# A change to a kernel

A Trainium2 kernel in Tile. Each change is traced through the code before it is run; then its result is given, and at the end why.

## The inputs

From the reference program:

~~~python
kernel_name = 'mk_gnn_resnorm_d1_gnn_r8_5393a1'
~~~

The reference program's inputs, by name, type and shape:

~~~text
x: float32 [6250, 128]
src: int32 [206250]
dst: int32 [206250]
edge_attr_32: float32 [206250, 32]
edge_attr_32_n2: float32 [206250, 32]
edge_weight: float32 [206250]
L0_gnn_rad_W1: float32 [32, 128]
L0_gnn_rad_b1: float32 [128]
L0_gnn_rad_W2: float32 [128, 128]
L0_gnn_rad_b2: float32 [128]
L0_gnn_sph_W1: float32 [32, 128]
L0_gnn_sph_b1: float32 [128]
L0_gnn_sph_W2: float32 [128, 128]
L0_gnn_sph_b2: float32 [128]
L0_gnn_Wq: float32 [128, 128]
L0_gnn_Wk: float32 [128, 128]
L0_gnn_Wv: float32 [128, 128]
~~~

## The kernel

This version passes the check below.

~~~python
import math
from contextlib import ExitStack
import numpy as np
import concourse.bass as bass
import concourse.tile as tile
from concourse import mybir
from concourse.bass import ds
from concourse.masks import make_identity
from concourse._compat import with_exitstack
F32 = mybir.dt.float32
BF16 = mybir.dt.bfloat16
U8 = mybir.dt.uint8
I32 = mybir.dt.int32
AF = mybir.ActivationFunctionType
OP = mybir.AluOpType
AX = mybir.AxisListType
PSUM = bass.MemoryType.PSUM
DRAM = bass.MemoryType.DRAM
SP = mybir.EngineType.SP
ACT = mybir.EngineType.Activation
WAIT = mybir.DependencyInfo(mybir.DependencyClass.Sync, mybir.DependencyReason.DATA)
P = 128
N = 6250
D = 128
HEADS = 8
HD = D // HEADS
R = 32
E = 206250
GT = 16
QT = 4
NQ = GT // QT
NG = math.ceil(E / (P * GT))
NT = NG * GT
EG = P * GT
EQ = P * QT
QUADS = math.ceil(E / EQ)
PAIRS = math.ceil(NG / 2)
NB = math.ceil(N / P)
NBC = 7
ROWS = (NB + 1) * P
W = 32
LB = 4
ROW_BYTES = 2 * D * 4
XQ = 8
SOON = 24
MSGS = 10
ACTS = 8
RING = 16
XU = 4
WRITE_LAG = 3
READY_LAG = 2
MAGIC = float(0x5f3759df)
CHECK = 20
XL = 3
X_FREE = 2
X_OLD = 10
FEATS_OLD = 5
NEIGHBORS = 16.0
EPS = 1e-5
SCALE = 1.0 / (math.sqrt(HD) * NEIGHBORS)
@with_exitstack
def gnn_kernel(ctx, tc, x, src, dst, weight, edges, rad_W1, rad_b1, rad_W2, rad_b2,
               sph_W1, sph_b1, sph_W2, sph_b2, Wq, Wk, Wv, out):
    nc = tc.nc
    const = ctx.enter_context(tc.tile_pool(name="const", bufs=1))
    dram = ctx.enter_context(tc.tile_pool(name="dram", bufs=1, space=DRAM))
    kv_tab = dram.tile([NB * P, 2 * D], F32, name="kv_tab")
    rel_lin = dram.tile([2, PAIRS, GT, P], BF16, name="rel_lin")
    rel_pair = dram.tile([PAIRS, NQ, NQ, 2, EQ], BF16, name="rel_pair")
    acc = dram.tile([ROWS, D], F32, name="acc")
    wkv = const.tile([P, 2 * D], F32, name="wkv")
    wq = const.tile([P, D], F32, name="wq")
    dst_i = const.tile([P, NT], I32, name="dst_i")
    src_i = const.tile([P, NT], I32, name="src_i")
    src_x = const.tile([P, math.ceil(XQ / NQ) * GT], I32, name="src_x")
    src_s = const.tile([P, SOON * QT], I32, name="src_s")
    scale = const.tile([P, NT], F32, name="scale")
    w1 = const.tile([P, D], F32, name="w1")
    w2 = const.tile([P, 2, D], F32, name="w2")
    b1 = const.tile([P, 2], F32, name="b1")
    b2 = const.tile([P, 2], F32, name="b2")
    bsum = const.tile([P, 1], F32, name="bsum")
    brow = const.tile([P, QT, D], BF16, name="brow")
    onesb = const.tile([P, P], BF16, name="onesb")
    ident = const.tile([P, P], F32, name="ident")
    col = const.tile([P, P], F32, name="col")
    row = const.tile([P, 1], F32, name="row")
    roww = const.tile([P, 1], F32, name="roww")
    ones = const.tile([P, P], F32, name="ones")
    eps = const.tile([P, 1], F32, name="eps")
    rel = const.tile([P, NT], F32, name="rel")
    gb_i = const.tile([1, NG], I32, name="gb_i")
    off = const.tile([P, NG, NQ], F32, name="off")
    rowq = const.tile([P, NG], F32, name="rowq")
    rowp = const.tile([P, NG], F32, name="rowp")
    gb = const.tile([P, NG], F32, name="gb")
    step = const.tile([P, NG - 1], F32, name="step")
    ends = const.tile([P, 8], F32, name="ends")
    general = const.tile([1, 1], I32, name="general")
    gp = ctx.enter_context(tc.tile_pool(name="group", bufs=2))
    ep = ctx.enter_context(tc.tile_pool(name="edge", bufs=2))
    acts = [ep.tile([P, EQ], F32, name=f"act_{n}", bufs=1) for n in range(ACTS)]
    aux = ctx.enter_context(tc.tile_pool(name="aux", bufs=1, space=PSUM))
    side = aux.tile([P, QT * P], F32, name="side")
    colp, rowwp = side[:, :P], side[:, P:P + 1]
    alphas = side[:, P + 1:P + 1 + QT * HEADS].rearrange("p (t h) -> p t h", h=HEADS)
    def quad_of(name, bufs, width=D):
        return ep.tile([P, QT, width], F32, name=name, bufs=bufs)
    def gather(o, table, index):
        return nc.gpsimd.indirect_dma_start(
            out=o, out_offset=None, in_=table,
            in_offset=bass.IndirectOffsetOnAxis(ap=index, axis=0))
    order = [g * NQ + j for g in range(NG) for j in (0, 2, 1, 3) if g * NQ + j < QUADS]
    kv_sems = [tc.alloc_semaphore(f"kv_{n}") for n in range(RING + 1)]
    kv_count = [0] * (RING + 1)
    kv_done = {}
    r_of = {}
    feats_of, relb_of, act_of, kv_of, hot_of, hotT_of, x_of, q_of, msg_of = ({} for _ in range(9))
    po_of, part_of, to_of, tot_of, xT_of, y0_of, kq_of, pick_of, pq_of, pw_of = ({} for _ in range(10))
    def gathers(q, *marks):
        kv = quad_of("kv", RING, 2 * D)
        at = len(kv_done) % RING
        for t in range(QT):
            last = (q, t) == (order[-1], QT - 1)
            n = RING if last else at
            index = src_s if q < SOON else src_i
            o = gather(kv[:, t, :], kv_tab, index[:, q * QT + t:q * QT + t + 1])
            tc.no_tile_sem_insts.add(o.ins.name)
            tc.add_to_no_dep_group("kv_last" if last else f"kv_{q}", o.ins)
            o.then_inc(kv_sems[n], 16)
            kv_count[n] += 16
            if t < len(marks) and marks[t] is not None:
                tc.add_manual_dep(o.ins, marks[t].ins.name, WAIT, reason="no gather ahead of TensorE")
        kv_of[q] = kv
        kv_done[q] = kv_sems[at], kv_count[at]
    def pair_of(u):
        return range(2 * u, min(2 * u + 2, NG))
    def load_feats(u, mark=None):
        pair = pair_of(u)
        feats = gp.tile([P, 2, EG // 2], F32, name="feats")
        for g in pair:
            feats_of[g] = feats[:, g - pair[0], :]
        o = nc.sync.dma_start(feats[:, :len(pair), :],
                              edges[pair[0]:pair[-1] + 1].rearrange("g p e -> p g e"))
        if mark is not None:
            tc.add_manual_dep(o.ins, mark.ins.name, WAIT, reason="one signal of TensorE a quad")
    def quads_in(g):
        return min(NQ, QUADS - g * NQ)
    def load_rel(u, pool, bufs):
        pair = pair_of(u)
        n = len(pair) * EQ
        relb = pool.tile([P, 2 * EQ], BF16, name="relb", bufs=bufs)
        for g in pair:
            relb_of[g] = relb[:, (g - pair[0]) * EQ:(g - pair[0] + 1) * EQ]
        r = rel_pair[u].rearrange("j n h e -> (j n) (h e)")[:, :n]
        nc.sync.dma_start(relb[:, :n], r[:, None, :].to_broadcast([NQ * NQ, W // NQ, n]))
    made = []
    def pick(g):
        n = quads_in(g)
        pick_of[g] = gp.tile([P, NQ, W], F32, name="pick")
        nc.vector.tensor_tensor(
            pick_of[g][:, :n, :], colp[:, None, :W].to_broadcast([P, n, W]),
            off[:, g, :n, None].to_broadcast([P, n, W]), op=OP.is_equal)
    def turn_q(g, pt):
        n = quads_in(g)
        o = nc.tensor.matmul(pt[:, :n * W], x_of[g], pick_of[g][:, :n, :], start=True, stop=True)
        for m in made:
            tc.declare_no_dep(o.ins, m.ins, reason="VectorE has read it")
        xT_of[g] = gp.tile([P, P], F32, name="xT")
        return lambda: nc.scalar.activation(xT_of[g][:, :n * W], pt[:, :n * W], AF.Copy)
    def make_q(g, pt):
        n = quads_in(g) * W
        nc.tensor.matmul(pt[:n, :D], xT_of[g][:, :n], wq, start=True, stop=True)
        q_of[g] = gp.tile([P, D], F32, name="q")
        return lambda: nc.scalar.activation(q_of[g][:n, :], pt[:n, :D], AF.Copy, scale=SCALE)
    def one_hots_T(g):
        hotT_of[g] = gp.tile([P, EQ], F32, name="hotT")
        nc.vector.tensor_tensor(hotT_of[g], relb_of[g], rowwp.to_broadcast([P, EQ]),
                                op=OP.is_equal)
    def one_hots(g):
        hot_of[g] = gp.tile([P, GT, W], F32, name="hot", bufs=3)
        nc.vector.tensor_tensor(
            hot_of[g], rel[:, g * GT:(g + 1) * GT, None].to_broadcast([P, GT, W]),
            colp[:, None, :W].to_broadcast([P, GT, W]), op=OP.is_equal)
    def rows_from(table, at):
        return table.bitcast(U8).rearrange("n b -> (n b)")[ds(at, P * D * 4)].rearrange(
            "(p b) -> p b", p=P)
    def load_x(g, mark=None):
        if g not in r_of:
            n = min(XU, NG - g)
            rows = nc.values_load_multi_w_load_instructions(
                gb_i[:1, g:g + n], engines=(SP,), min_val=0, max_val=(N - P) * D * 4,
                skip_runtime_bounds_check_because="the table is clamped to it")[1]
            r_of.update(zip(range(g, g + n), rows))
        x_of[g] = gp.tile([P, D], F32, name="x", bufs=XL + 4)
        o = nc.sync.dma_start(x_of[g].bitcast(U8), rows_from(x, r_of[g]))
        if mark is not None:
            tc.add_manual_dep(o.ins, mark.ins.name, WAIT, reason="one signal of TensorE a quad")
    manual = ctx.enter_context(ExitStack())
    manual.enter_context(tc.manual_schedule())
    nc.sync.dma_start(src_x, src[:, :math.ceil(XQ / NQ) * GT])
    nc.scalar.dma_start(wkv[:, :D], Wk)
    nc.scalar.dma_start(wkv[:, D:], Wv)
    nc.scalar.dma_start(wq, Wq)
    make_identity(nc, ident)
    nc.gpsimd.iota(col, pattern=[[1, P]], base=0, channel_multiplier=0,
                   allow_small_or_imprecise_dtypes=True)
    nc.gpsimd.iota(row, pattern=[[1, 1]], base=0, channel_multiplier=1,
                   allow_small_or_imprecise_dtypes=True)
    nc.vector.memset(ones, 1.0)
    nc.vector.memset(eps, EPS)
    lit = const.tile([P, 1], F32, name="lit")
    nc.scalar.activation(lit, eps, AF.Silu)
    nc.vector.memset(ends, 0.0)
    nc.vector.memset(onesb, 1.0)
    with tc.tile_pool(name="nodes", bufs=1) as nodes, \
            tc.tile_pool(name="nodes_ps", bufs=2, space=PSUM) as nps:
        chunks = [(c, min(QT, NB - c)) for c in range(0, NB, QT)]
        quads_x = order[:XQ]
        xs_of, mark_of = {}, {}
        smalls = []
        for i, (w, b, bb) in enumerate(((rad_W2, rad_b1, rad_b2), (sph_W2, sph_b1, sph_b2))):
            smalls += [(w2[:, i, :], w), (b1[:, i:i + 1], b[:, None]), (b2[:, i:i + 1], bb[:, None])]
        for i, w in enumerate((rad_W1, sph_W1, rad_W1, sph_W1)):
            smalls.append((w1[i * R:(i + 1) * R, :], w))
        def load_nodes(k):
            c, n = chunks[k]
            xs = acts[k % ACTS].rearrange("p (t d) -> p t d", d=D)
            xs_of[k] = xs
            full = min(n, N // P - c)
            if full > 0:
                nc.sync.dma_start(xs[:, :full, :],
                                  x[c * P:(c + full) * P, :].rearrange("(p n) d -> p n d", p=P))
            if full < n:
                nc.vector.memset(xs[:, full, :], 0.0)
                nc.sync.dma_start(xs[:N - (c + full) * P, full, :], x[(c + full) * P:, :])
        def gather_x(q, mark=None):
            xs_of[q, "x"] = xs = quad_of("msg", MSGS)
            for t in range(QT):
                o = gather(xs[:, t, :], x, src_x[:, q * QT + t:q * QT + t + 1])
                if mark is not None:
                    tc.add_manual_dep(o.ins, mark.ins.name, WAIT, reason="TensorE is in time")
        def turn(k, n):
            pt = nps.tile([P, QT, P], F32, name="pt", bufs=3)
            for i in range(n):
                nc.tensor.transpose(pt[:, i, :], xs_of[k][:, i, :], ident)
            xT_of[k] = nodes.tile([P, QT, P], F32, name="xT", bufs=4)
            nc.scalar.activation(xT_of[k][:, :n, :], pt[:, :n, :], AF.Copy)
        def k_and_v(k, n):
            kvs = quad_of("kv", RING, 2 * D)
            for h in range(0, n, 2):
                m = min(2, n - h)
                pk = nps.tile([P, 2, 2 * D], F32, name="pk", bufs=3)
                for i in range(m):
                    mark_of[k] = nc.tensor.matmul(pk[:, i, :], xT_of[k][:, h + i, :], wkv,
                                                  start=True, stop=True)
                nc.vector.tensor_copy(kvs[:, h:h + m, :], pk[:, :m, :])
            return kvs
        def store(k, kvs):
            c, n = chunks[k]
            nc.sync.dma_start(kv_tab[c * P:(c + n) * P, :].rearrange("(p n) d -> p n d", p=P),
                              kvs[:, :n, :])
        qbs = []
        relT = nodes.tile([P, math.ceil(NT / P), P], BF16, name="relT")
        df = rel[:1, :NG * NQ]
        b_in = nodes.tile([P, 2, D], F32, name="b_in")
        b_left = nodes.tile([P, D], F32, name="b_left")
        b_part = nodes.tile([P, D], BF16, name="b_part")
        b_all = nodes.tile([P, D], F32, name="b_all")
        b_row = nodes.tile([P, 3], F32, name="b_row")
        for i, b in enumerate((rad_b2, sph_b2)):
            smalls.append((b_in[:, i, :], b[None, :].to_broadcast([P, D])))
        def bias_rows():
            nc.vector.tensor_tensor(b_left, b_in[:, 0, :], b_in[:, 1, :], op=OP.add)
            for i in range(3):
                nc.vector.tensor_copy(b_part, b_left)
                nc.vector.tensor_scalar(b_row[:, i:i + 1], roww, float(i), None, op0=OP.is_equal)
                if i == 0:
                    nc.vector.tensor_scalar(b_all, b_part, b_row[:, 0:1], None, op0=OP.mult)
                else:
                    nc.vector.scalar_tensor_tensor(b_all, b_part, b_row[:, i:i + 1], b_all,
                                                   op0=OP.mult, op1=OP.add)
                if i < 2:
                    nc.vector.tensor_tensor(b_left, b_left, b_part, op=OP.subtract)
            nc.vector.tensor_copy(brow, b_all[:, None, :].to_broadcast([P, QT, D]))
        def firsts():
            nc.vector.tensor_copy(df, dst_i[:1, ::QT])
        def starts():
            pq = nps.tile([P, NG * NQ], F32, name="pb", bufs=1)
            nc.tensor.matmul(pq, ones[:1, :], df, start=True, stop=True)
            nc.vector.tensor_scalar(pq, pq, float(N - W), 0.0, op0=OP.min, op1=OP.max)
            qbs.append(pq.rearrange("p (g j) -> p g j", j=NQ))
        def receivers(part):
            g = slice(part * NG // 4, (part + 1) * NG // 4)
            t = slice(g.start * GT, g.stop * GT)
            relv, dstv = (v[:, t].rearrange("p (g j t) -> p g j t", j=NQ, t=QT) for v in (rel, dst_i))
            nc.vector.tensor_tensor(
                relv, dstv, qbs[0][:, g, :, None].to_broadcast([P, g.stop - g.start, NQ, QT]),
                op=OP.subtract)
        def tables():
            qb = qbs[0]
            nc.vector.tensor_scalar(gb, qb[:, :, 0], float(N - P), None, op0=OP.min)
            nc.vector.tensor_scalar(gb_i, gb[:1], float(D * 4), None, op0=OP.mult)
            load_x(0)
            for j in range(NQ):
                b = slice(j * W, (j + 1) * W)
                nc.vector.tensor_scalar(roww[b, :], row[b, :], float(j * W), None, op0=OP.subtract)
                nc.vector.tensor_tensor(rowq[b], qb[b, :, j], gb[b], op=OP.subtract)
            nc.vector.tensor_scalar(rowq, rowq, roww, None, op0=OP.add)
            nc.vector.scalar_tensor_tensor(off, gb[:, :, None].to_broadcast([P, NG, NQ]), row, qb,
                                           op0=OP.add, op1=OP.subtract)
            nc.vector.tensor_copy(rowwp, roww)
            nc.vector.tensor_copy(colp, col)
        def steps():
            nc.vector.tensor_tensor(step, gb[:, 1:], gb[:, :NG - 1], op=OP.subtract)
            nc.vector.tensor_scalar(rowp[:, 1:], step, -1.0, row, op0=OP.mult, op1=OP.add)
            nc.vector.memset(rowp[:, :1], -1.0)
        def turn_rel(t):
            n = min(P, NT - t)
            pt = nps.tile([P, QT, P], F32, name="pt", bufs=3)
            nc.tensor.transpose(pt[:n, 0, :], rel[:, t:t + n], ident)
            nc.scalar.activation(relT[:n, t // P, :], pt[:n, 0, :], AF.Copy)
        def store_rel(c, d):
            ends_at = [min(d, (NG + 1 - h) // 2) for h in range(2)]
            for u in range(c, min(c + NQ, d)):
                for h, e in enumerate(ends_at):
                    p, n = u % NQ * 2 * GT + h * GT, len(range(u, e, NQ))
                    nc.sync.dma_start(
                        rel_lin[h, u:e:NQ].rearrange("n m e -> m n e"),
                        relT[p:p + GT, u // NQ:u // NQ + n, :])
            for h, e in enumerate(ends_at):
                r = rel_lin[h].rearrange("u (j t) e -> (u j) (t e)", t=QT)
                m = e - (e - c) % NQ
                for x, y in ((c, m), (m, e)):
                    if x < y:
                        nc.sync.dma_start(
                            rel_pair[x:y, :, :, h, :].rearrange("u j n e -> (u j) n e"),
                            r[x * NQ:y * NQ, None, :].to_broadcast([(y - x) * NQ, NQ, EQ]))
        def first_rel():
            turn_rel(0)
            store_rel(0, 1)
        AHEAD = RING - 2
        beside = {3: [firsts], 4: [starts], 5: [lambda: receivers(0)], 6: [tables],
                  7: [first_rel], 11: [steps]}
        q0 = []
        def first_q(f):
            q0.append(nps.tile([P, NG * NQ], F32, name="pb", bufs=1)[:, :P])
            f(0, q0[-1])()
        n = len(chunks)
        beside.update({n + 1: [lambda: pick(0)], n + 2: [lambda: first_q(turn_q), lambda: one_hots_T(0)],
                       n + 3: [lambda: one_hots(0)], n + 4: [lambda: first_q(make_q)], n + 5: [bias_rows]})
        for part in range(1, 4):
            beside.setdefault(7 + part, []).append(lambda part=part: receivers(part))
        behind = {2 * j: quads_x[j + X_FREE] for j in range(XQ - X_FREE)}
        for q in quads_x[:X_FREE]:
            gather_x(q)
        warm = nps.tile([P, NG * NQ], F32, name="pb", bufs=1)
        for _ in range(12):
            nc.tensor.transpose(warm[:, :P], ident, ident)
        for k in range(8):
            load_nodes(k)
            if k == 5:
                nc.sync.dma_start(dst_i, dst)
        work = [(k, n) for k, (c, n) in enumerate(chunks)] + [((q, "x"), QT) for q in quads_x]
        turn(*work[0])
        turn(*work[1])
        for i, (k, n) in enumerate(work):
            if i + 2 < len(work):
                turn(*work[i + 2])
            kvs = k_and_v(k, n)
            for o, w in smalls[i:i + 1]:
                nc.scalar.dma_start(o, w)
            if i in behind:
                gather_x(behind[i], mark_of[k])
            if i >= len(chunks):
                kv_of[k[0]] = kvs
                a, b = ((j - len(chunks)) * (math.ceil(NT / P) - 1) // XQ for j in (i, i + 1))
                for t in range(a + 1, b + 1):
                    turn_rel(t * P)
                for f in beside.get(i, []):
                    f()
                continue
            store(k, kvs)
            if k + 8 < len(chunks):
                load_nodes(k + 8)
            if k == 4:
                nc.sync.dma_start(src_s, src[:, :SOON * QT])
            for f in beside.get(k, []):
                f()
            if i == len(chunks) - 1:
                load_rel(0, gp, 1)
                load_feats(0)
                for g in range(1, XL):
                    load_x(g)
                load_feats(1)
                nc.sync.dma_start(scale, weight)
                nc.sync.dma_start(src_i, src)
        for n, q in enumerate(order[XQ:AHEAD - 1]):
            gathers(q, mark_of[quads_x[n + 2 + (n > 1)], "x"] if n else None)
        nc.vector.tensor_tensor(bsum, b2[:, 0:1], b2[:, 1:2], op=OP.add)
        store_rel(1, PAIRS)
    with tc.tile_pool(name="ps", bufs=1, space=PSUM) as pp, tc.tile_pool(name="loop", bufs=1) as lp:
        turns = [side[:, n * P:(n + 1) * P] for n in (2, 3)]
        def next_part():
            turns.append(turns.pop(0))
            return turns[-1]
        def hidden_of(q, i):
            g, j = divmod(q, NQ)
            r0, c0 = 2 * R * (j // 2) + i * R, EQ * (j % 2)
            act_of[q, i] = pp.tile([P, EQ], F32, name="ph", bufs=3)
            return nc.tensor.matmul(act_of[q, i], w1[r0:r0 + R, :],
                                    feats_of[g][r0:r0 + R, c0:c0 + EQ], start=True, stop=True)
        def biases(q):
            f = (q % NQ ^ 1) * W
            pw = pp.tile([P, EQ], F32, name="pw", bufs=2)
            nc.tensor.matmul(pw, onesb[f:f + 3, :], brow[f:f + 3].rearrange("p t d -> p (t d)"),
                             start=True, stop=False)
            pw_of[q] = pw.rearrange("p (t d) -> p t d", d=D)
        def q_at_edges(q):
            g, j = divmod(q, NQ)
            b = slice(j * W, (j + 1) * W)
            pq_of[q] = pp.tile([P, QT, D], F32, name="pq")
            made.clear()
            for t in range(QT):
                if t == QT // 2:
                    biases(q)
                o = nc.tensor.matmul(pq_of[q][:, t, :], hotT_of[g][b, t * P:(t + 1) * P],
                                     q_of[g][b, :], start=True, stop=True)
                made.append(o)
            return o
        def after(o, mark, reason="one signal of TensorE a quad"):
            tc.add_manual_dep(o.ins, mark.ins.name, WAIT, reason=reason)
        def first_layers(q):
            return [hidden_of(q, i) for i in range(2)][-1]
        silu_by = []
        def silus(q, mark, between=None):
            for i in range(2):
                act = acts[len(silu_by) % ACTS]
                o = nc.scalar.activation(act, act_of[q, i], AF.Silu, bias=b1[:, i:i + 1])
                if len(silu_by) >= ACTS:
                    tc.declare_no_dep(o.ins, silu_by[-ACTS].ins, reason="TensorE has read it")
                silu_by.append(o)
                if i == 0:
                    after(o, mark)
                act_of[q, i] = act
                if i == 0 and between:
                    between()
        def weigh(q):
            pw = pw_of[q]
            for t in range(QT):
                for i in range(2):
                    o = nc.tensor.matmul(pw[:, t, :], act_of[q, i][:, t * P:(t + 1) * P], w2[:, i, :],
                                         start=False, stop=(t == QT - 1 and i == 1))
                if t == QT // 2 - 1:
                    half = o
            return half, o
        def multiply(q, mark=None, t=slice(0, QT)):
            if t.start == 0:
                kq_of[q] = quad_of("kq", 3)
            waits = [(f"kv_{q}", kv_done[q])] if t.start == 0 and q in kv_done else []
            if q == order[-1] and t.stop == QT:
                waits.append(("kv_last", (kv_sems[RING], kv_count[RING])))
            for group, done in waits:
                o = nc.vector.wait_ge(*done)
                tc.declare_fence(o.ins, group=group)
            o = nc.vector.tensor_tensor(kq_of[q][:, t, :], pq_of[q][:, t, :], kv_of[q][:, t, :D],
                                        op=OP.mult)
            if mark is not None:
                after(o, mark)
        def scores(q, t=slice(0, QT), weighted=True):
            n = t.stop - t.start
            m = kq_of[q][:, t, :]
            nc.vector.tensor_tensor(m, pw_of[q][:, t, :], m, op=OP.mult)
            alpha = alphas[:, t, :]
            nc.vector.tensor_reduce(alpha, m.rearrange("p t (h e) -> p t h e", e=HD), AX.X, OP.add)
            if not weighted:
                return alpha
            nc.vector.tensor_tensor(
                alpha, alpha,
                scale[:, q * QT + t.start:q * QT + t.stop, None].to_broadcast([P, n, HEADS]),
                op=OP.mult)
            return alpha
        def messages(q, alpha, t=slice(0, QT)):
            if t.start == 0:
                msg_of[q] = quad_of("msg", MSGS)
            nc.vector.tensor_tensor(
                msg_of[q][:, t, :].rearrange("p t (h e) -> p t h e", e=HD),
                kv_of[q][:, t, D:].rearrange("p t (h e) -> p t h e", e=HD),
                alpha[:, :, :, None].to_broadcast([P, t.stop - t.start, HEADS, HD]), op=OP.mult)
        def sum_quads(g, t, j=None):
            if g not in po_of:
                po_of[g] = pp.tile([P, D], F32, name="po")
            for j in range(NQ) if j is None else (j,):
                o = nc.tensor.matmul(po_of[g][j * W:(j + 1) * W, :], hot_of[g][:, j * QT + t, :],
                                     msg_of[g * NQ + j][:, t, :], start=(t == 0), stop=(t == QT - 1))
            return o
        def wide_one_hots(q):
            t = slice(q * QT, (q + 1) * QT)
            d = gp.tile([P, QT], F32, name="d", bufs=NQ)
            nc.vector.tensor_copy(d, dst_i[:, t])
            nc.vector.tensor_scalar(d, d, gb[:, q // NQ:q // NQ + 1], None, op0=OP.subtract)
            hot_of[q, "wide"] = lp.tile([P, QT, P], F32, name="hots", bufs=3)
            nc.vector.tensor_tensor(hot_of[q, "wide"], d[:, :, None].to_broadcast([P, QT, P]),
                                    colp[:, None, :].to_broadcast([P, QT, P]), op=OP.is_equal)
        def weigh_wide(q):
            for t in range(QT):
                hot = hot_of[q, "wide"][:, t, :]
                nc.scalar.activation(hot, hot, AF.Identity, scale=scale[:, q * QT + t:q * QT + t + 1],
                                     bias=ends[:, 7:8])
        def sum_wide(q, t, start=False, stop=False):
            nc.tensor.matmul(po_of[q // NQ], hot_of[q, "wide"][:, t, :], msg_of[q][:, t, :],
                             start=start, stop=stop)
        def place(g):
            to = to_of[g] = gp.tile([P, 2, P], F32, name="to" if g < NG - 2 else f"to_{NG - g}",
                                    bufs=2 if g < NG - 2 else 1)
            if g < NG - 1:
                nc.vector.tensor_scalar(to[:, 0, :], colp, rowq[:, g:g + 1], None, op0=OP.is_equal)
            nc.vector.tensor_scalar(to[:, 1, :], colp, rowp[:, g:g + 1], None, op0=OP.is_equal)
        def part_sums(g):
            n = quads_in(g) * W
            part_of[g] = gp.tile([P, D], F32, name="part")
            nc.scalar.activation(part_of[g][:n, :], po_of[g][:n, :], AF.Copy)
        def sum_group(g, bank=None, whole=False):
            n, part, to = quads_in(g) * W, part_of[g], to_of[g]
            ph = pp.tile([P, EQ], F32, name=bank, bufs=3) if bank else next_part()
            nc.tensor.matmul(ph[:, :D], to[:n, 0, :], part[:n, :], start=True, stop=(g == 0))
            if g:
                nc.tensor.matmul(ph[:, :D], to[:, 1, :], tot_of[g - 1], start=False, stop=True)
            tot_of[g] = gp.tile([P, D], F32, name="tot")
            copy = lambda: nc.scalar.activation(tot_of[g], ph[:, :D], AF.Copy)
            return (copy, ph) if whole else copy
        def first_of(g):
            return max(g - (g - (NG - LB)) % LB, 0)
        def y0(g):
            return y0_of[first_of(g)][0][:, g - first_of(g), :]
        def moments(g, total, added=None):
            first = first_of(g)
            if g == first:
                y0_of[g] = (lp.tile([P, LB, D], F32, name="y0", bufs=3), gp.tile([P, LB, 2], F32, name="mv"))
            y, mv = y0_of[first]
            k = g - first
            if added is None:
                nc.vector.tensor_tensor(y[:, k, :], total, x_of[g], op=OP.add)
            st = gp.tile([P, 6], F32, name="st")
            nc.vector.bn_stats(st, y[:, k, :] if added is None else added)
            nc.vector.bn_aggr(mv[:, k, :], st)
        def shifts(a, b, rs):
            first, n = first_of(a), b - a
            shift = gp.tile([P, LB], F32, name="shift")
            nc.vector.scalar_tensor_tensor(shift[:, :n], y0_of[first][1][:, a - first:b - first, 0],
                                           -1.0, rs[:, :n], op0=OP.mult, op1=OP.mult)
            return shift
        def scaled(g, rs, shift, slot, total=None):
            y = y0_of[first_of(g)][0][:, g - first_of(g), :]
            nc.scalar.activation(y, y if total is None else total, AF.Identity, scale=rs, bias=shift)
            written.append((g, y, slot))
        root_steps = []
        def inverse_roots(a, b):
            n = b - a
            v, rs, h = (gp.tile([P, LB], F32, name=name) for name in ("v", "rs", "h"))
            v, r, h = v[:, :n], rs[:, :n], h[:, :n]
            def begin(i):
                nc.vector.tensor_scalar(v, y0_of[a][1][:, :n, 1], EPS, None, op0=OP.add)
                nc.vector.tensor_scalar(r.bitcast(I32), v.bitcast(I32), -0.5, MAGIC, op0=OP.mult, op1=OP.add)
            def newton(i):
                nc.vector.tensor_tensor(h, r, r, op=OP.mult)
                nc.vector.scalar_tensor_tensor(h, h, -0.5, v, op0=OP.mult, op1=OP.mult)
                nc.vector.scalar_tensor_tensor(r, h, 1.5, r, op0=OP.add, op1=OP.mult)
            def end(i):
                newton(i)
                shift = shifts(a, b, rs)
                for g in range(a, b):
                    ready.append((g, rs[:, g - a:g - a + 1], shift[:, g - a:g - a + 1]))
                ready_at.append(min(i + READY_LAG, (NG - 1) * NQ - 2))
            root_steps.extend((begin, newton, newton, end))
        def statistics(g):
            moments(g, tot_of[g])
            if g < NG - LB and first_of(g + 1) > g:
                inverse_roots(first_of(g), g + 1)
        def write_rows(n=1, slot=None):
            for _ in range(min(n, len(written))):
                if slot is not None and slot < written[0][2] + WRITE_LAG:
                    return
                g, y, _ = written.pop(0)
                nc.sync.dma_start(rows_from(out, r_of.pop(g)), y.bitcast(U8))
        def outside(o, values, low, high):
            lo = gp.tile([values.shape[0], 2], F32, name="lo", bufs=2)
            nc.vector.tensor_reduce(lo[:, 0:1], values, AX.X, OP.min)
            nc.vector.tensor_reduce(lo[:, 1:2], values, AX.X, OP.max)
            nc.vector.tensor_scalar(lo[:, 0:1], lo[:, 0:1], float(low), None, op0=OP.is_lt)
            nc.vector.scalar_tensor_tensor(o, lo[:, 1:2], float(high), lo[:, 0:1],
                                           op0=OP.is_gt, op1=OP.add)
        checks = [lambda: outside(ends[:, 0:1], rel, 0, W - 1),
                  lambda: outside(ends[:, 1:2], rowq, 0, P - 1),
                  lambda: outside(ends[:, 2:3], step, 0, P),
                  lambda: outside(ends[:, 3:4], gb[:, :1], 0, 0),
                  lambda: outside(ends[:, 4:5], gb[:, NG - 1:], N - P, N - P)]
        def verdict():
            pe = pp.tile([P, D], F32, name="po")
            nc.tensor.matmul(pe[:1, :8], ones[:, :1], ends, start=True, stop=True)
            found = gp.tile([1, 1], F32, name="found")
            nc.vector.tensor_reduce(found, pe[:1, :8], AX.X, OP.add)
            nc.vector.tensor_scalar(general, found, 0.0, None, op0=OP.is_gt)
        written, ready, ready_at = [], [], []
        load_rel(1, lp, 2)
        silus(order[0], first_layers(order[0]))
        pick(1)
        q_at_edges(order[0])
        mark = first_layers(order[1])
        silus(order[1], mark)
        gathers(order[AHEAD - 1], mark)
        multiply(order[0])
        weighed = weigh(order[0])
        mark = weighed[1]
        seen = [mark] * X_OLD
        for g in range(NG - 1):
            for slot, j in enumerate((0, 2, 1, 3)):
                q = g * NQ + j
                i = g * NQ + slot
                turned, past, last = None, seen[-X_OLD], seen[-1]
                if slot == 0 and g == CHECK + len(checks) + 1:
                    verdict()
                if slot == 0:
                    turned = turn_q(g + 1, next_part())
                if slot == 1 and 2 <= g:
                    turned = sum_group(g - 2)
                if slot == 2:
                    turned = make_q(g + 1, next_part())
                if 1 <= g:
                    for t in ((), (0, 1), (2,), (3,))[slot]:
                        mark = sum_quads(g - 1, t)
                (half, whole), begun = weighed, first_layers(order[i + 2])
                mark = q_at_edges(order[i + 1])
                seen.append(mark)
                weighed = weigh(order[i + 1])
                def copies():
                    if turned:
                        turned()
                    if 1 <= g and slot == 3:
                        part_sums(g - 1)
                silus(order[i + 2], mark, copies)
                if ready and ready_at[-1] <= i:
                    scaled(*ready.pop(0), i)
                if i + AHEAD < len(order):
                    gathers(order[i + AHEAD], last, half, whole, begun)
                multiply(order[i + 1], mark)
                messages(q, scores(q))
                if slot == 0:
                    if g + XL < NG:
                        load_x(g + XL, past)
                if slot == 1 and g % 2 == 0 and 2 <= g and g + 2 < NG:
                    load_feats((g + 2) // 2, seen[-FEATS_OLD])
                if slot == 2 and g % 2 == 1 and g + 3 < NG:
                    load_rel((g + 3) // 2, lp, 2)
                if slot == 0 and 1 <= g:
                    one_hots(g)
                if slot == 1:
                    one_hots_T(g + 1)
                    if g + 2 < NG:
                        pick(g + 2)
                if slot == (2 if g < NG - 2 else 0) and 1 <= g:
                    place(g - 1)
                if slot == 1:
                    write_rows(1, i)
                for _ in range(min(len(root_steps), 1 if g < NG - 2 else 2)):
                    root_steps.pop(0)(i)
                if slot == (3 if g < NG - 2 else 2):
                    if 2 <= g:
                        statistics(g - 2)
                if slot == 3:
                    if CHECK <= g < CHECK + len(checks):
                        checks[g - CHECK]()
                if g == NG - 4 and slot == 0:
                    place(NG - 2)
                if g == NG - 4 and slot == 1:
                    wide_one_hots(order[-1])
                if g == NG - 4 and slot == 3:
                    place(NG - 1)
                if g == NG - 3 and slot in (0, 2):
                    wide_one_hots(order[slot // 2 - 3])
                if g == NG - 2 and slot == 0:
                    n = nc.values_load(general, min_val=0, max_val=1)
                if g == NG - 3 and slot in (1, 3):
                    weigh_wide(order[slot // 2 - 3])
                if g == NG - 2 and slot == 1:
                    weigh_wide(order[-1])
        g, (a, b, c) = NG - 1, order[-3:]
        first_layers(c)
        mark = q_at_edges(b)
        weigh(b)
        silus(c, mark)
        while ready:
            scaled(*ready.pop(0), 0)
        sd = gp.tile([P, LB], F32, name="sd")
        rs = gp.tile([P, LB], F32, name="rs")
        def roots(a, b):
            i, j = a - (NG - LB), b - (NG - LB)
            nc.scalar.activation(sd[:, i:j], y0_of[NG - LB][1][:, i:j, 1], AF.Sqrt, bias=eps)
        def inverses(a, b):
            i, j = a - (NG - LB), b - (NG - LB)
            nc.vector.reciprocal(rs[:, i:j], sd[:, i:j])
        def normalized(g, engine, total):
            i, y = g - (NG - LB), y0(g)
            engine.tensor_scalar(y, total, y0_of[NG - LB][1][:, i, 0:1], rs[:, i:i + 1],
                                 op0=OP.subtract, op1=OP.mult)
            return y
        def sum_added(g, bank):
            ph = bank[:, D:2 * D]
            nc.tensor.matmul(ph, ident, x_of[g], start=True, stop=False)
            nc.tensor.matmul(ph, to_of[g][:, 0, :], part_of[g], start=False, stop=False)
            nc.tensor.matmul(ph, to_of[g][:, 1, :], tot_of[g - 1], start=False, stop=True)
            return ph
        def scaled_and_sent(g, total):
            i = g - (NG - LB)
            inverses(g, g + 1)
            shift = shifts(g, g + 1, rs[:, i:i + 1])
            scaled(g, rs[:, i:i + 1], shift[:, 0:1], 0, total)
            write_rows(1)
        first, second = slice(0, QT - 1), slice(QT - 1, QT)
        roots(g - 3, g - 2)
        write_rows(len(written))
        messages(a, scores(a, weighted=False))
        multiply(b, mark)
        mark = q_at_edges(c)
        turned, bank = sum_group(g - 2, "ph", True)
        y2 = sum_added(g - 2, bank)
        for t in range(QT):
            sum_quads(g - 1, t)
        turned()
        part_sums(g - 1)
        scaled_and_sent(g - 3, None)
        weigh(c)
        turned, bank = sum_group(g - 1, "ph", True)
        y1 = sum_added(g - 1, bank)
        messages(b, scores(b, weighted=False))
        po_of[g] = pp.tile([P, D], F32, name="po")
        nc.tensor.matmul(po_of[g], ident, x_of[g], start=True, stop=False)
        for q in (a, b):
            for t in range(QT):
                sum_wide(q, t)
        moments(g - 2, None, added=y2)
        roots(g - 2, g - 1)
        turned()
        nc.tensor.matmul(po_of[g], to_of[g][:, 1, :], tot_of[g - 1], start=False, stop=False)
        multiply(c, mark, first)
        scaled_and_sent(g - 2, y2)
        alpha = scores(c, first, weighted=False)
        moments(g - 1, None, added=y1)
        roots(g - 1, g)
        messages(c, alpha, first)
        for t in range(QT - 1):
            sum_wide(c, t)
        multiply(c, None, second)
        scaled_and_sent(g - 1, y1)
        messages(c, scores(c, second, weighted=False), second)
        sum_wide(c, QT - 1, stop=True)
        moments(g, None, added=po_of[g])
        roots(g, g + 1)
        inverses(g, g + 1)
        normalized(g, nc.vector, po_of[g])
        nc.sync.dma_start(out[N - P:, :], y0(g))
        assert not written and not ready
    manual.close()
    def scatter_add(index, values):
        nc.gpsimd.indirect_dma_start(out=acc, out_offset=bass.IndirectOffsetOnAxis(ap=index, axis=0),
                                     in_=values, in_offset=None, compute_op=OP.add)
    def general_group(g):
        with tc.tile_pool(name="lg", bufs=1) as lg, tc.tile_pool(name="lb", bufs=1) as lb, \
                tc.tile_pool(name="lps", bufs=1, space=PSUM) as pp:
            feats = lg.tile([P, EG // 2], F32, name="feats_l")
            nc.sync.dma_start(feats, edges[ds(g, 1)].rearrange("o p e -> (o p) e"))
            cols = ds(g * GT, GT)
            src_g = lg.tile([P, GT], I32, name="src_g")
            nc.vector.tensor_copy(src_g, src_i[:, cols])
            dst_g = lg.tile([P, GT], I32, name="dst_g")
            nc.vector.tensor_copy(dst_g, dst_i[:, cols])
            dstf_g = lg.tile([P, GT], F32, name="dstf_g")
            nc.vector.tensor_copy(dstf_g, dst_g)
            scale_g = lg.tile([P, GT], F32, name="scale_g")
            nc.vector.tensor_copy(scale_g, scale[:, cols])
            for j in range(NQ):
                kv = lb.tile([P, QT, 2 * D], F32, name="kv_l")
                qe = lb.tile([P, QT, D], F32, name="qe_l")
                xe = lb.tile([P, QT, D], F32, name="xe_l")
                for t in range(j * QT, (j + 1) * QT):
                    gather(kv[:, t % QT, :], kv_tab, src_g[:, t:t + 1])
                    gather(xe[:, t % QT, :], x, dst_g[:, t:t + 1])
                px = pp.tile([P, QT, P], F32, name="px_l")
                for t in range(QT):
                    nc.tensor.transpose(px[:, t, :], xe[:, t, :], ident)
                nc.vector.tensor_copy(xe, px)
                pq = pp.tile([P, QT, D], F32, name="pq_l")
                for t in range(QT):
                    nc.tensor.matmul(pq[:, t, :], xe[:, t, :], wq, start=True, stop=True)
                nc.vector.tensor_scalar(qe, pq, SCALE, None, op0=OP.mult)
                r0, c0 = 2 * R * (j // 2), EQ * (j % 2)
                act = lb.tile([P, 2, EQ], F32, name="act_l")
                for i in range(2):
                    ph = pp.tile([P, EQ], F32, name="ph_l")
                    r = slice(r0 + i * R, r0 + (i + 1) * R)
                    nc.tensor.matmul(ph, w1[r, :], feats[r, c0:c0 + EQ], start=True, stop=True)
                    nc.scalar.activation(act[:, i, :], ph, AF.Silu, bias=b1[:, i:i + 1])
                pt = pp.tile([P, EQ], F32, name="pt_l")
                for i in range(2):
                    nc.tensor.matmul(pt, w2[:, i, :], act[:, i, :], start=(i == 0), stop=(i == 1))
                wt = act[:, 0, :]
                nc.vector.tensor_scalar(wt, pt, bsum, None, op0=OP.add)
                pw = pp.tile([P, QT, D], F32, name="pw_l")
                for t in range(QT):
                    nc.tensor.transpose(pw[:, t, :], wt[:, t * P:(t + 1) * P], ident)
                m = qe
                nc.vector.tensor_tensor(m, qe, kv[:, :, :D], op=OP.mult)
                nc.vector.tensor_tensor(m, m, pw, op=OP.mult)
                alpha = lb.tile([P, QT, HEADS], F32, name="alpha_l")
                nc.vector.tensor_reduce(alpha, m.rearrange("p t (h e) -> p t h e", e=HD), AX.X, OP.add)
                nc.vector.tensor_tensor(
                    alpha, alpha,
                    scale_g[:, j * QT:(j + 1) * QT, None].to_broadcast([P, QT, HEADS]), op=OP.mult)
                msg = xe
                nc.vector.tensor_tensor(
                    msg.rearrange("p t (h e) -> p t h e", e=HD),
                    kv[:, :, D:].rearrange("p t (h e) -> p t h e", e=HD),
                    alpha[:, :, :, None].to_broadcast([P, QT, HEADS, HD]), op=OP.mult)
                for t in range(QT):
                    d = dstf_g[:, j * QT + t:j * QT + t + 1]
                    pd = pp.tile([P, P], F32, name="pd")
                    nc.tensor.transpose(pd, d.to_broadcast([P, P]), ident)
                    same = lb.tile([P, P], F32, name="same")
                    nc.vector.tensor_scalar(same, pd, d, None, op0=OP.is_equal)
                    earlier = lb.tile([P, P], F32, name="earlier")
                    nc.vector.tensor_tensor(earlier, same, before, op=OP.mult)
                    to = lb.tile([P, 4], F32, name="to")
                    nc.vector.tensor_reduce(to[:, 0:1], earlier, AX.X, OP.max)
                    nc.vector.tensor_tensor(to[:, 1:2], spare, d, op=OP.subtract)
                    nc.vector.tensor_tensor(to[:, 2:3], to[:, 1:2], to[:, 0:1], op=OP.mult)
                    to_i = lb.tile([P, 1], I32, name="to_i")
                    nc.vector.tensor_tensor(to_i, to[:, 2:3], d, op=OP.add)
                    ps = pp.tile([P, D], F32, name="ps_l")
                    nc.tensor.matmul(ps, same, msg[:, t, :], start=True, stop=True)
                    part = lb.tile([P, D], F32, name="part_l")
                    nc.scalar.activation(part, ps, AF.Copy)
                    scatter_add(to_i, part)
    def general_rows(r):
        with tc.tile_pool(name="ln", bufs=1) as lp:
            a = lp.tile([P, D], F32, name="a")
            nc.sync.dma_start(a, acc[ds(r, P), :])
            st = lp.tile([P, 6], F32, name="st_l")
            nc.vector.bn_stats(st, a)
            mv = lp.tile([P, 2], F32, name="mv_l")
            nc.vector.bn_aggr(mv, st)
            sd = lp.tile([P, 1], F32, name="sd_l")
            nc.scalar.activation(sd, mv[:, 1:2], AF.Sqrt, bias=eps)
            rs = lp.tile([P, 1], F32, name="rs_l")
            nc.vector.reciprocal(rs, sd)
            y = lp.tile([P, D], F32, name="y_l")
            nc.vector.tensor_scalar(y, a, mv[:, 0:1], rs, op0=OP.subtract, op1=OP.mult)
            nc.sync.dma_start(out[ds(r, P), :], y)
    with tc.If(n == 0, preferred_fallthrough_block=False) as held:
        pass
    with held.Else():
        before = const.tile([P, P], F32, name="before")
        nc.vector.tensor_scalar(before, col, row, None, op0=OP.is_lt)
        spare = const.tile([P, 1], F32, name="spare")
        nc.vector.tensor_scalar(spare, row, float(NB * P), None, op0=OP.add)
        nc.sync.dma_start(acc[:N, :], x)
        with tc.For_i(0, NG, 1) as g:
            general_group(g)
        with tc.For_i(0, N - P, P) as r:
            general_rows(r)
        general_rows(N - P)
_WEIGHTS = ["rad_W1", "rad_b1", "rad_W2", "rad_b2", "sph_W1", "sph_b1", "sph_W2", "sph_b2",
            "Wq", "Wk", "Wv"]
def _columns(v, mode):
    return np.pad(np.asarray(v), (0, NT * P - E), mode=mode).reshape(NT, P).T
def _features(*both):
    halves = [np.pad(np.asarray(v), ((0, NT * P - E), (0, 0))).reshape(NG, 2, EG // 2, R)
              for v in both]
    return np.stack(halves, axis=2).transpose(0, 1, 2, 4, 3).reshape(NG, P, EG // 2)
def kernel(**inputs):
    import concourse.bacc as bacc
    from concourse.bass_utils import run_bass_kernel_spmd
    given = {
        "x": inputs["x"],
        "src": _columns(inputs["src"], "edge"),
        "dst": _columns(inputs["dst"], "edge"),
        "weight": _columns(inputs["edge_weight"], "constant"),
        "edges": _features(inputs["edge_attr_32"], inputs["edge_attr_32_n2"]),
        **{w: inputs["L0_gnn_" + w] for w in _WEIGHTS},
    }
    nc = bacc.Bacc("TRN2", target_bir_lowering=False, num_devices=1)
    arrays, args = {}, []
    for name, v in given.items():
        v = np.ascontiguousarray(v)
        arrays[f"in_{name}"] = v
        args.append(nc.dram_tensor(f"in_{name}", v.shape, mybir.dt.from_np(v.dtype),
                                   kind="ExternalInput").ap())
    out = nc.dram_tensor("out_0", (N, D), F32, kind="ExternalOutput").ap()
    with tile.TileContext(nc) as tc:
        gnn_kernel(tc, *args, out)
    return run_bass_kernel_spmd(nc, [arrays], core_ids=[0]).results[0]["out_0"]
~~~

## The check

Each version is built for the chip and then run in the instruction-level simulator with its race detector on. The run must end, and the outputs must be finite and agree with the reference within bounds. A version can fail by a data race, a semaphore race, a deadlock, NaN or inf, wrong values, a read of memory that it has not written, or a refusal by the build. The simulator fills memory that was never written with NaN and refuses most reads of bytes that still belong to an earlier tile. Tile gives a tile its slot at its first write; tiles of one tag take their slots in the order in which the code first writes them, while other ready work may be reordered; a deadlock over slots is found when the kernel is built.

## Change 1, to the kernel above

~~~diff
--- before.py
+++ after.py
@@ -103,7 +103,7 @@
     aux = ctx.enter_context(tc.tile_pool(name="aux", bufs=1, space=PSUM))
     side = aux.tile([P, QT * P], F32, name="side")
     colp, rowwp = side[:, :P], side[:, P:P + 1]
-    alphas = side[:, P + 1:P + 1 + QT * HEADS].rearrange("p (t h) -> p t h", h=HEADS)
+    alphas = side[:, 2 * P:2 * P + QT * HEADS].rearrange("p (t h) -> p t h", h=HEADS)
     def quad_of(name, bufs, width=D):
         return ep.tile([P, QT, width], F32, name=name, bufs=bufs)
     def gather(o, table, index):
@@ -154,7 +154,6 @@
             relb_of[g] = relb[:, (g - pair[0]) * EQ:(g - pair[0] + 1) * EQ]
         r = rel_pair[u].rearrange("j n h e -> (j n) (h e)")[:, :n]
         nc.sync.dma_start(relb[:, :n], r[:, None, :].to_broadcast([NQ * NQ, W // NQ, n]))
-    made = []
     def pick(g):
         n = quads_in(g)
         pick_of[g] = gp.tile([P, NQ, W], F32, name="pick")
@@ -163,9 +162,7 @@
             off[:, g, :n, None].to_broadcast([P, n, W]), op=OP.is_equal)
     def turn_q(g, pt):
         n = quads_in(g)
-        o = nc.tensor.matmul(pt[:, :n * W], x_of[g], pick_of[g][:, :n, :], start=True, stop=True)
-        for m in made:
-            tc.declare_no_dep(o.ins, m.ins, reason="VectorE has read it")
+        nc.tensor.matmul(pt[:, :n * W], x_of[g], pick_of[g][:, :n, :], start=True, stop=True)
         xT_of[g] = gp.tile([P, P], F32, name="xT")
         return lambda: nc.scalar.activation(xT_of[g][:, :n * W], pt[:, :n * W], AF.Copy)
     def make_q(g, pt):
@@ -400,10 +397,7 @@
         nc.vector.tensor_tensor(bsum, b2[:, 0:1], b2[:, 1:2], op=OP.add)
         store_rel(1, PAIRS)
     with tc.tile_pool(name="ps", bufs=1, space=PSUM) as pp, tc.tile_pool(name="loop", bufs=1) as lp:
-        turns = [side[:, n * P:(n + 1) * P] for n in (2, 3)]
-        def next_part():
-            turns.append(turns.pop(0))
-            return turns[-1]
+        sums = pp.tile([P, QT, D], F32, name="po")
         def hidden_of(q, i):
             g, j = divmod(q, NQ)
             r0, c0 = 2 * R * (j // 2) + i * R, EQ * (j % 2)
@@ -420,13 +414,11 @@
             g, j = divmod(q, NQ)
             b = slice(j * W, (j + 1) * W)
             pq_of[q] = pp.tile([P, QT, D], F32, name="pq")
-            made.clear()
             for t in range(QT):
                 if t == QT // 2:
                     biases(q)
                 o = nc.tensor.matmul(pq_of[q][:, t, :], hotT_of[g][b, t * P:(t + 1) * P],
                                      q_of[g][b, :], start=True, stop=True)
-                made.append(o)
             return o
         def after(o, mark, reason="one signal of TensorE a quad"):
             tc.add_manual_dep(o.ins, mark.ins.name, WAIT, reason=reason)
@@ -489,7 +481,7 @@
                 alpha[:, :, :, None].to_broadcast([P, t.stop - t.start, HEADS, HD]), op=OP.mult)
         def sum_quads(g, t, j=None):
             if g not in po_of:
-                po_of[g] = pp.tile([P, D], F32, name="po")
+                po_of[g] = sums[:, 0, :]
             for j in range(NQ) if j is None else (j,):
                 o = nc.tensor.matmul(po_of[g][j * W:(j + 1) * W, :], hot_of[g][:, j * QT + t, :],
                                      msg_of[g * NQ + j][:, t, :], start=(t == 0), stop=(t == QT - 1))
@@ -522,7 +514,7 @@
             nc.scalar.activation(part_of[g][:n, :], po_of[g][:n, :], AF.Copy)
         def sum_group(g, bank=None, whole=False):
             n, part, to = quads_in(g) * W, part_of[g], to_of[g]
-            ph = pp.tile([P, EQ], F32, name=bank, bufs=3) if bank else next_part()
+            ph = pp.tile([P, EQ], F32, name=bank, bufs=3) if bank else sums[:, 3, :]
             nc.tensor.matmul(ph[:, :D], to[:n, 0, :], part[:n, :], start=True, stop=(g == 0))
             if g:
                 nc.tensor.matmul(ph[:, :D], to[:, 1, :], tot_of[g - 1], start=False, stop=True)
@@ -596,7 +588,7 @@
                   lambda: outside(ends[:, 3:4], gb[:, :1], 0, 0),
                   lambda: outside(ends[:, 4:5], gb[:, NG - 1:], N - P, N - P)]
         def verdict():
-            pe = pp.tile([P, D], F32, name="po")
+            pe = sums[:, 0, :]
             nc.tensor.matmul(pe[:1, :8], ones[:, :1], ends, start=True, stop=True)
             found = gp.tile([1, 1], F32, name="found")
             nc.vector.tensor_reduce(found, pe[:1, :8], AX.X, OP.add)
@@ -617,28 +609,31 @@
             for slot, j in enumerate((0, 2, 1, 3)):
                 q = g * NQ + j
                 i = g * NQ + slot
-                turned, past, last = None, seen[-X_OLD], seen[-1]
+                turned, past, last = [], seen[-X_OLD], seen[-1]
                 if slot == 0 and g == CHECK + len(checks) + 1:
                     verdict()
-                if slot == 0:
-                    turned = turn_q(g + 1, next_part())
-                if slot == 1 and 2 <= g:
-                    turned = sum_group(g - 2)
-                if slot == 2:
-                    turned = make_q(g + 1, next_part())
-                if 1 <= g:
-                    for t in ((), (0, 1), (2,), (3,))[slot]:
-                        mark = sum_quads(g - 1, t)
                 (half, whole), begun = weighed, first_layers(order[i + 2])
                 mark = q_at_edges(order[i + 1])
                 seen.append(mark)
+                if slot == 0 and 2 <= g:
+                    turned.append(sum_group(g - 2))
+                if slot == (2 if g == 0 else 0):
+                    turned.append(make_q(g + 1, sums[:, 2, :]))
+                if slot == (3 if g == 0 else 0) and g + 2 < NG:
+                    turned.append(turn_q(g + 2, sums[:, 1, :]))
+                if slot == 0 and g == 0:
+                    turned.append(turn_q(1, sums[:, 1, :]))
+                if 1 <= g:
+                    for t in ((), (0, 1), (2,), (3,))[slot]:
+                        sum_quads(g - 1, t)
                 weighed = weigh(order[i + 1])
                 def copies():
-                    if turned:
-                        turned()
+                    for copy in turned:
+                        copy()
                     if 1 <= g and slot == 3:
                         part_sums(g - 1)
-                silus(order[i + 2], mark, copies)
+                silus(order[i + 2], mark)
+                copies()
                 if ready and ready_at[-1] <= i:
                     scaled(*ready.pop(0), i)
                 if i + AHEAD < len(order):
@@ -656,8 +651,12 @@
                     one_hots(g)
                 if slot == 1:
                     one_hots_T(g + 1)
-                    if g + 2 < NG:
-                        pick(g + 2)
+                    if g == 0:
+                        pick(2)
+                    elif g + 3 < NG:
+                        pick(g + 3)
+                if slot == 3 and g == 0:
+                    pick(3)
                 if slot == (2 if g < NG - 2 else 0) and 1 <= g:
                     place(g - 1)
                 if slot == 1:
@@ -733,7 +732,7 @@
         turned, bank = sum_group(g - 1, "ph", True)
         y1 = sum_added(g - 1, bank)
         messages(b, scores(b, weighted=False))
-        po_of[g] = pp.tile([P, D], F32, name="po")
+        po_of[g] = sums[:, 0, :]
         nc.tensor.matmul(po_of[g], ident, x_of[g], start=True, stop=False)
         for q in (a, b):
             for t in range(QT):
~~~

### Trace

1. The diff, hunk by hunk.
- Hunk 1: `alphas` moves within PSUM tile `side` from columns 129..160 to 256..287.
- Hunk 2: list `made` removed.
- Hunk 3: `turn_q` loses its `declare_no_dep` calls.
- Hunk 4: `turns` and `next_part` (columns 256..511 of `side`) removed; one PSUM tile `sums` [128, 4, 128] fp32, tag "po", is added.
- Hunk 5: `q_at_edges` no longer fills `made`.
- Hunk 6: `po_of[g]` becomes `sums[:, 0, :]`.
- Hunk 7: `sum_group` without a bank writes `sums[:, 3, :]`.
- Hunk 8: `verdict` writes `sums[:, 0, :]`.
- Hunk 9: `sum_group`, `make_q` (`sums[:, 2, :]`), `turn_q` (`sums[:, 1, :]`) move to slot 0 after `q_at_edges`; `turn_q` runs a group earlier; copies follow both Silus.
- Hunk 10: `pick` runs a group earlier.
- Hunk 11: the last group's `po_of[g]` is `sums[:, 0, :]`.

2. Constants. NG = ceil(206250/2048) = 101, QUADS = ceil(206250/512) = 403, group 100 has 3 quads. The loop runs g = 0..99. XL = 3, so tag "x" has 7 slots; "pick", "xT", "q", "part", "tot" have 2.

3. PSUM space. `side` 1, `sums` 4·128·4 = 2048 bytes = 1 bank, "ph" 3, "pw" 2, "pq" 1: 8 banks, the full count. `alphas` columns 256..287 lie inside 512, clear of `colp` (0..127) and `rowwp` (128). In the loop TensorE no longer touches `side`; VectorE alone does.

4. Written-bits in `sums`. The Trainium skill, "PSUM — Partial Sum Buffer", states that a matmul with the first flag clears the bits of its whole bank on the quadrants it writes, so two groups open at once in one bank and quadrant cannot both use it. Does any `start=True` fall inside an open group? Middle trip g = 50: slot 0 issues `sum_group(48)` (start, then accumulate with stop, back to back), `make_q(51)`, `turn_q(52)`, each closed at once. Slot 1 issues `sum_quads(49, 0)` with `start=(t == 0)` on four separate quadrants, then t = 1; slots 2 and 3 give t = 2 and 3. The conditions `slot == (2 if g == 0 else 0)` and `slot == (3 if g == 0 else 0)` put starts in slots 2 and 3 only at g = 0, where `1 <= g` excludes `sum_quads`. `verdict` runs at g = 26, slot 0, after `part_sums(24)` at g = 25, slot 3. The same page states that matmuls complete in program order, so no group is interrupted. In the tail `sum_group(..., "ph", True)` uses other banks; the open `po_of[100]` group starts with `ident` over 128 partitions, after `part_sums(g - 1)`.

5. Bank sharing between engines. TensorE writes and ScalarE copies now meet in one tile. Tile serialises same-bank accesses of two engines within a tensor, and the diff adds no `declare_no_dep`. The removed one could only take ordering away, so removing it weakens none. `verdict`'s VectorE read of `pe[:1, :8]` falls under the same tracking.

6. xT and q, first trips. g = 0: slot 0 `turn_q(1)` and its copy allocate xT1; slot 2 `make_q(1)` reads it; slot 3 `turn_q(2)` gives xT2. g = 1 slot 0: `make_q(2)` reads xT2, `turn_q(3)` takes the slot of xT1, whose reader is past. q2 takes the slot of q0. The last reader of q0 is `q_at_edges(order[3])` at i = 2, earlier. In general q(g+1) replaces q(g−1), last read at i = 4(g−1)+2, and is first read at i = 4g+3. Last trips: `turn_q(100)` at g = 98, `make_q(100)` at g = 99, n = 96 rows. These rings close.

7. Inputs of `turn_q(g + 2)` at slot 0 of g. `x_of[g+2]` comes from `load_x(g + XL)` at slot 0 of g−1; x1, x2 are loaded in the prologue. Present in time. Groups up to 100 are picked: `pick(g + 3)` with g + 3 < 101 ends at g = 97.

8. The "pick" ring of 2 slots, in program order: pick0 (prologue, read by `first_q(turn_q)`), pick1 before the loop, read at g = 0 slot 0. pick2 at g = 0 slot 1 takes the slot of pick0; read by `turn_q(2)` at slot 3. pick3 at the end of g = 0 slot 3 takes the slot of pick1, already read. Live now: pick3, and pick2 just read. g = 1 slot 0: `turn_q(3)` reads pick3. g = 1 slot 1: pick4 takes the slot of pick2. g = 2 slot 0 reads pick4; slot 1 pick5 replaces pick3. Each new tile follows the read of the one two back; no slot cycle.

9. `sum_group(g - 2)` moved from slot 1 to slot 0. Are its inputs written? `part_of[g-2]` comes from `part_sums` at trip g−1, slot 3. `to_of[g-2]` comes from `place` at trip g−1, slot 2 for g−1 < 99; trips up to 99 need trip 98 at most: `sum_group(97)` uses `place(97)` at g = 98, slot 2. `place(98)` at g = 99 slot 0 takes the slot of to96, read at g = 98. `tot_of[g-3]` was copied at trip g−1 slot 0. tot(g−2) replaces tot(g−4), read by `sum_group(g-3)` and `statistics(g-4)` at trip g−2, both earlier. `statistics(g - 2)` at slot 3 (slot 2 at g = 99) follows the copy. Tail `sum_group(98)` reads tot97, written at g = 99 slot 0.

10. Cross-engine cycle at slot 0 of trip g. TensorE: first layers, `q_at_edges`, then writes into `sums`, which wait for the ScalarE copy `part_sums` of trip g−1 slot 3; that copy needs `sum_quads` t = 3, earlier on TensorE. The ScalarE copies wait on matmuls issued before `weigh`. At slot 1, `sum_quads` waits for those copies, which follow Silus depending on `mark`, earlier. `weigh(order[i + 1])` reads activations from the previous trip. Every wait points backward in program order.

11. Marks. `mark` passed to `silus` and `multiply` was already the `q_at_edges` result, so dropping `mark = sum_quads` changes nothing. The Silu `declare_no_dep` against the writer 8 back concerns an act read by `weigh` three iterations earlier; the Silu waits on `mark`, issued after that `weigh` on TensorE. The hand semaphores `kv_sems` are untouched. The gathers into "kv" signal `kv_sems` and are held behind TensorE by `last`, `half`, `whole`, `begun`; the slot reused held order[i−2], read by `messages` at i−2. `half` is `weigh(order[i])`, issued at i−1; `last` is `q_at_edges(order[i])`, whose "pq" slot waits on `multiply(order[i−1])` at i−2, which precedes `messages` of i−2 on VectorE. The relative order of these instructions is the same after the diff, and the tile's slot handover remains with Tile; what `no_tile_sem_insts` drops is not among the printed lines.

12. Unwritten reads. `part_sums` reads `sums[:n, 0, :]`, all four quadrants written for g ≤ 99. Copies of xT and q read exactly `[:, :n * W]` and `[:n, :D]` as written. `alphas` is written by `tensor_reduce` before each read.

13. Weighing. No certain fault appeared in banks, rings or ordering. The riskiest new access is four users of the one bank `sums`; it is closed by `for t in ((), (0, 1), (2,), (3,))[slot]`, which leaves slot 0 free of open accumulation, with the g = 0 exceptions guarded by `if 1 <= g`. A lesser risk is the manually ordered gathers under changed waits. The forecast is a pass.

Verdict before the run: it passes the check (chance of passing: 80 in 100).

### Result

The version passed the check.

## Why change 1 passed

A near version failed with a data race:

~~~text
PsumBankConflict: PSUM bank conflict (core 0): PE WRITE(side_110) and the earlier DVE READ(side_110) both use PSUM bank 0, partitions 0-31, and nothing orders them: the earlier instruction is DVE instruction #100 and engine PE is only synchronized with DVE instructions through #97.
Prior Instruction I-967 : DVE TensorTensor out=[dt.float32@pick_966_set:[[128, 128], [1, 128]]] in=[dt.float32@side_110_set:[[512, 128], [0, 4], [1, 32]], dt.float32@off_86_set+8:[[404, 128], [1, 4], [0, 32]]] op=AluOpType.is_equal  update:S[DVE_49]+=2
[cut]
~~~

From that version to this one (the hunks that bear on the fault; 7 others are left out):

~~~diff
--- before.py
+++ after.py
@@ -155,41 +155,29 @@
         r = rel_pair[u].rearrange("j n h e -> (j n) (h e)")[:, :n]
         nc.sync.dma_start(relb[:, :n], r[:, None, :].to_broadcast([NQ * NQ, W // NQ, n]))
-    made = []
-    reads = []
-    def small(o, but=None):
-        for r in reads[-3 * QT:]:
-            if r is not but:
-                tc.declare_no_dep(o.ins, r.ins, reason="columns and scores lie beside it")
-        return o
-    picks = {}
     def pick(g):
         n = quads_in(g)
         pick_of[g] = gp.tile([P, NQ, W], F32, name="pick")
-        picks[g] = nc.vector.tensor_tensor(
+        nc.vector.tensor_tensor(
             pick_of[g][:, :n, :], colp[:, None, :W].to_broadcast([P, n, W]),
             off[:, g, :n, None].to_broadcast([P, n, W]), op=OP.is_equal)
-        reads.append(picks[g])
     def turn_q(g, pt):
         n = quads_in(g)
-        o = nc.tensor.matmul(pt[:, :n * W], x_of[g], pick_of[g][:, :n, :], start=True, stop=True)
-        for m in made:
-            tc.declare_no_dep(o.ins, m.ins, reason="VectorE has read it")
-        small(o, picks[g])
+        nc.tensor.matmul(pt[:, :n * W], x_of[g], pick_of[g][:, :n, :], start=True, stop=True)
         xT_of[g] = gp.tile([P, P], F32, name="xT")
         return lambda: nc.scalar.activation(xT_of[g][:, :n * W], pt[:, :n * W], AF.Copy)
     def make_q(g, pt):
         n = quads_in(g) * W
-        small(nc.tensor.matmul(pt[:n, :D], xT_of[g][:, :n], wq, start=True, stop=True))
+        nc.tensor.matmul(pt[:n, :D], xT_of[g][:, :n], wq, start=True, stop=True)
         q_of[g] = gp.tile([P, D], F32, name="q")
         return lambda: nc.scalar.activation(q_of[g][:n, :], pt[:n, :D], AF.Copy, scale=SCALE)
     def one_hots_T(g):
         hotT_of[g] = gp.tile([P, EQ], F32, name="hotT")
-        reads.append(nc.vector.tensor_tensor(hotT_of[g], relb_of[g], rowwp.to_broadcast([P, EQ]),
-                                             op=OP.is_equal))
+        nc.vector.tensor_tensor(hotT_of[g], relb_of[g], rowwp.to_broadcast([P, EQ]),
+                                op=OP.is_equal)
     def one_hots(g):
         hot_of[g] = gp.tile([P, GT, W], F32, name="hot", bufs=3)
-        reads.append(nc.vector.tensor_tensor(
+        nc.vector.tensor_tensor(
             hot_of[g], rel[:, g * GT:(g + 1) * GT, None].to_broadcast([P, GT, W]),
-            colp[:, None, :W].to_broadcast([P, GT, W]), op=OP.is_equal))
+            colp[:, None, :W].to_broadcast([P, GT, W]), op=OP.is_equal)
     def rows_from(table, at):
         return table.bitcast(U8).rearrange("n b -> (n b)")[ds(at, P * D * 4)].rearrange(
@@ -410,8 +398,5 @@
         store_rel(1, PAIRS)
     with tc.tile_pool(name="ps", bufs=1, space=PSUM) as pp, tc.tile_pool(name="loop", bufs=1) as lp:
-        turns = [side[:, n * P:(n + 1) * P] for n in (2, 3)]
-        def next_part():
-            turns.append(turns.pop(0))
-            return turns[-1]
+        sums = pp.tile([P, QT, D], F32, name="po")
         def hidden_of(q, i):
             g, j = divmod(q, NQ)
@@ -532,8 +515,8 @@
         def sum_group(g, bank=None, whole=False):
             n, part, to = quads_in(g) * W, part_of[g], to_of[g]
-            ph = pp.tile([P, EQ], F32, name=bank, bufs=3) if bank else next_part()
-            small(nc.tensor.matmul(ph[:, :D], to[:n, 0, :], part[:n, :], start=True, stop=(g == 0)))
+            ph = pp.tile([P, EQ], F32, name=bank, bufs=3) if bank else sums[:, 3, :]
+            nc.tensor.matmul(ph[:, :D], to[:n, 0, :], part[:n, :], start=True, stop=(g == 0))
             if g:
-                small(nc.tensor.matmul(ph[:, :D], to[:, 1, :], tot_of[g - 1], start=False, stop=True))
+                nc.tensor.matmul(ph[:, :D], to[:, 1, :], tot_of[g - 1], start=False, stop=True)
             tot_of[g] = gp.tile([P, D], F32, name="tot")
             copy = lambda: nc.scalar.activation(tot_of[g], ph[:, :D], AF.Copy)
@@ -627,26 +610,29 @@
                 q = g * NQ + j
                 i = g * NQ + slot
-                turned, past, last = None, seen[-X_OLD], seen[-1]
+                turned, past, last = [], seen[-X_OLD], seen[-1]
                 if slot == 0 and g == CHECK + len(checks) + 1:
                     verdict()
-                if slot == 0:
-                    turned = turn_q(g + 1, next_part())
-                if slot == 1 and 2 <= g:
-                    turned = sum_group(g - 2)
-                if slot == 2:
-                    turned = make_q(g + 1, next_part())
-                if 1 <= g:
-                    for t in ((), (0, 1), (2,), (3,))[slot]:
-                        mark = sum_quads(g - 1, t)
                 (half, whole), begun = weighed, first_layers(order[i + 2])
                 mark = q_at_edges(order[i + 1])
                 seen.append(mark)
+                if slot == 0 and 2 <= g:
+                    turned.append(sum_group(g - 2))
+                if slot == (2 if g == 0 else 0):
+                    turned.append(make_q(g + 1, sums[:, 2, :]))
+                if slot == (3 if g == 0 else 0) and g + 2 < NG:
+                    turned.append(turn_q(g + 2, sums[:, 1, :]))
+                if slot == 0 and g == 0:
+                    turned.append(turn_q(1, sums[:, 1, :]))
+                if 1 <= g:
+                    for t in ((), (0, 1), (2,), (3,))[slot]:
+                        sum_quads(g - 1, t)
                 weighed = weigh(order[i + 1])
                 def copies():
-                    if turned:
-                        turned()
+                    for copy in turned:
+                        copy()
                     if 1 <= g and slot == 3:
                         part_sums(g - 1)
-                silus(order[i + 2], mark, copies)
+                silus(order[i + 2], mark)
+                copies()
                 if ready and ready_at[-1] <= i:
                     scaled(*ready.pop(0), i)
~~~

The fragile place is the bank of `side`, where VectorE reads `colp` and `rowwp` and writes `alphas`. The Trainium skill, "PSUM — Partial Sum Buffer", states that two engines on one bank and quadrant collide even on disjoint columns; the message applies that rule.

The near version kept `turns = [side[:, n * P:(n + 1) * P] for n in (2, 3)]` as matmul outputs and wrapped those matmuls in `small`, which calls `tc.declare_no_dep` against `reads[-3 * QT:]`. I-967 is a `pick`: it reads `side_110`, and `off_86_set+8` gives g = 8 / `NQ` = 2, issued at g = 0, slot 1. The write is not named; it is likely `make_q(g + 1, next_part())` at slot 2, whose `small` exempts no read. The earlier passing kernel also wrote into `side`, but kept Tile's ordering against those reads.

This version moves these outputs to `sums = pp.tile([P, QT, D], F32, name="po")`, so no matmul targets `side`, and no dependency on `sums` is waived. The new risk, a `start=True` inside an open sum in that bank, is closed in the loop by `((), (0, 1), (2,), (3,))[slot]`: the other starts there stand in slot 0, or at g = 0, where `if 1 <= g` skips `sum_quads`. The chip was not run.

The trace in hindsight. The forecast was right. Steps 3 to 5 decided it: TensorE leaves `side`, no start falls inside an open group in `sums`, and no dependency is waived there. Step 9 is false in "read by `sum_group(g-3)` and `statistics(g-4)` at trip g−2": `sum_group(g-3)` runs at trip g−1, slot 0, still before tot(g−2) is written, so the ring closes. Step 5 rested on Tile's bank ordering and step 11 on what `no_tile_sem_insts` drops, neither printed in the kernel. The result settles the doubt about the gathers for this simulator run only.

To carry over. When small matmul outputs are moved between PSUM tiles, list every engine that touches each bank and every `declare_no_dep` on those accesses, since disjoint columns of one bank and quadrant still collide. Then check that no `start=True` lands inside an accumulation open in the shared bank and quadrant.
